# A change to a kernel

A Trainium2 kernel in raw Bass. Each change is traced through the code before it is run; then its result is given, and at the end why.

## The inputs

From the reference program:

~~~python
kernel_name = 'mk_decoder_preln_d1_seqx_r8_9d40ed'
~~~

The reference program's inputs, by name, type and shape:

~~~text
x: float32 [4, 512, 128]
ctx_1024: float32 [4, 77, 128]
L0_attn_w_norm_in: float32 [128]
L0_attn_conv_w: float32 [128, 4]
L0_attn_conv_b: float32 [128]
L0_attn_wq: float32 [128, 512]
L0_attn_wk: float32 [128, 512]
L0_attn_wv: float32 [128, 1024]
L0_attn_w_out: float32 [1024, 128]
L0_attn_w_spike: float32 [128, 512]
L0_attn_w_au: float32 [128, 64]
L0_attn_b_au: float32 [64]
L0_attn_w_ad: float32 [64, 512]
L0_attn_b_ad: float32 [512]
L0_attn_alpha_spike: float32 [1, 8, 64]
L0_attn_w_beta: float32 [128, 8]
L0_attn_b_beta: float32 [8]
L0_attn_beta_spike: float32 [1, 8, 64]
L0_attn_w_hn: float32 [8, 128]
L0_attn_w_u1: float32 [128, 64]
L0_attn_b_u1: float32 [64]
L0_attn_w_u2: float32 [64, 128]
L0_attn_b_u2: float32 [128]
L0_attn_w_ffn: float32 [128]
L0_attn_w_ff1: float32 [128, 512]
L0_attn_w_ff3: float32 [128, 512]
L0_attn_w_ff2: float32 [512, 128]
L0_xattn_Wq: float32 [128, 1024]
L0_xattn_bq: float32 [1024]
L0_xattn_Wk: float32 [128, 1024]
L0_xattn_bk: float32 [1024]
L0_xattn_Wv: float32 [128, 1024]
L0_xattn_bv: float32 [1024]
L0_xattn_Wo: float32 [1024, 128]
L0_xattn_bo: float32 [128]
L0_xattn_ln_gamma: float32 [128]
L0_xattn_ln_beta: float32 [128]
L0_ffn_k0: bool [256, 512]
L0_ffn_k1: bool [512, 512]
L0_ffn_k2: bool [512, 128]
L0_ffn_s0: float32 []
L0_ffn_s1: float32 []
L0_ffn_s2: float32 []
~~~

## The kernel

This version passes the check below. Parts that the changes do not touch are left out, as marked.

~~~python
from contextlib import ExitStack
import concourse.bass as bass
from concourse import mybir
P = 128
F32 = mybir.dt.float32
U32 = mybir.dt.uint32
U8 = mybir.dt.uint8
ACT = mybir.ActivationFunctionType
ALU = mybir.AluOpType
AX = mybir.AxisListType
VEC = {}
_at = 0
# ... lines 13 to 18 left out
NVEC = _at
def decoder_kernel(nc, x, ctx_in, vec_in, wq, wk, w_spike, wv, w_out, w_au, w_ad, w_beta, w_u1, w_u2,
                   w_ff1, w_ff3, w_ff2, Wq, Wk, Wv, Wo, k0, k1, k2, out):
    B, T, D = x.shape
    TOK = B * T
    NT = TOK // P
    DK, DV = 64, 128
    HP = wq.shape[1] // P
    C = 64
    NC = T // C
    LEVELS = 6
# ... lines 30 to 37 left out
    with ctx:
        def sb(name, shape, dt=F32):
            return ctx.enter_context(nc.sbuf_tensor(name, shape, dt))
        def sem(name):
            return ctx.enter_context(nc.semaphore(name))
        banks = ctx.enter_context(nc.psum_tensor("banks", [P, 8 * 512], F32))
        bank = [banks[:, 512 * i:512 * i + 512] for i in range(8)]
        qT = sb("qT", [P, HP, TOK])
        kT = sb("kT", [P, HP, TOK])
        gates = sb("gates", [P, 2, HP, TOK])
        aT, bT = gates[:, 0], gates[:, 1]
        zT = sb("zT", [P, TOK])
        hT = sb("hT", [P, TOK])
# ... lines 51 to 56 left out
        mask = sb("mask", [P, LEVELS, P])
        vec = sb("vec", [P, NVEC])
# ... lines 59 to 73 left out
        def v(name, i=0, rows=P):
            return vec[0:rows, VEC[name][0] + i:VEC[name][0] + i + 1]
# ... lines 76 to 79 left out
        auT_all = region([TOK])
# ... lines 81 to 83 left out
        NQK = 2 * HP
        GROUPS = 4
        ROWS = P // GROUPS
        NPAIR = T // P
        PAIR = T // NPAIR
# ... lines 89 to 100 left out
        sq_buf = region([NQK, T])
        nrm_at = used[0]
        nrm = region([T])
        nrm_e = region([T])
        pick = region([2 * ROWS + 2])
        rr, bh, bz, r2 = [region([NT]) for _ in range(4)]
        prologue_end = used[0]
        mom = sb("mom", [P, 6, NT])
        half = sb("half", [P, NT])
# ... lines 110 to 116 stand in the diff
        def in_pair(t, k):
# ... lines 118 to 123 stand in the diff
            return in_pair(kT[:, k], NPAIR - 2)
        def sig(k):
            return in_pair(qT[:, k % 2], NPAIR - 1)
        conv_diag = in_pair(qT[:, 2], NPAIR - 1)
        def by_batch(ps):
            return ps.rearrange("p (b t) -> p b t", b=B)
        def qk_dst(j, k):
# ... lines 131 to 137 stand in the diff
        sum_done, mean_ok, ss_ok = sem("sum_done"), sem("mean_ok"), sem("ss_ok")
        st, std_ok = sem("st"), sem("std_ok")
        cw_ok, hn_ok, zn_ok = sem("cw_ok"), sem("hn_ok"), sem("zn_ok")
        hn_mm, h0_ok, zn_mm, zT_ok = sem("hn_mm"), sem("h0_ok"), sem("zn_mm"), sem("zT_ok")
        conv_mm, sig_ok, h_ok = sem("conv_mm"), sem("sig_ok"), sem("h_ok")
        sd_mm, sd_ok = sem("sd_mm"), sem("sd_ok")
# ... lines 144 to 146 left out
        bc_mm, qk_ok = sem("bc_mm"), sem("qk_ok")
        charged, fired = sem("charged"), sem("fired")
        NQ_ALL = NQK * NPAIR
        NSD = HP * NPAIR
# ... lines 151 to 157 left out
        def charge(ve, t):
# ... lines 159 to 161 left out
            ve.scalar_tensor_tensor(mem[:, :, t], neg_mem, -0.9, mem[:, :, t], ALU.mult, ALU.add).then_inc(charged, 1)
# ... lines 163 to 174 left out
        spare_at = [HP * TOK]
# ... lines 176 to 178 left out
        beta_ring = spare_region([2, HP, TOK // NC])
        EA = spare_region([3, LEVELS + 1, HP, C])
# ... lines 181 to 185 left out
        Z = region([LEVELS - 1, HP, C])
        X = region([HP, C])
        assert used[0] <= au_at
        used[0] = au_at
        KS = region([2, HP, C])
        tot_two = [[None] + [region([HP, C >> l]) for l in range(1, LEVELS)] for _ in range(2)]
# ... lines 192 to 208 left out
        late_mask = region([LEVELS, W])
# ... lines 210 to 246 left out
        NKQ = LEVELS + 1
        NKS = LEVELS
        NTOT = LEVELS - 1
        NINV = LEVELS - 1
        NX = NINV - 1
        NZERO = 6
        NFOLD = LEVELS + 1
# ... lines 254 to 290 left out
            def at_scan(i):
                return i * QUARTER if HP <= i < GATES else None
            for i in range(-3, ROUNDS + 1):
                body(*[at_round(i + k) for k in (-1, 0, 1, 2, 3)], at_gate(i + 7), at_gate(i + 6),
                     at_scan(i + 11), i + 3 if i < -1 else None)
        with nc.Block() as block:
# ... lines 297 to 305 stand in the diff
                                 (wau_sb, w_au), (wad_sb[0:R], w_ad.rearrange("d (a n) -> d a n", a=HP)),
                                 (wbeta_sb, w_beta),
                                 (wv_sb[:, :, :, :], wv.rearrange("d (a b n) -> d a b n", a=HP, b=2)),
                                 (wu1_sb[:, :], w_u1), (wu2_sb[:, :], w_u2)):
                    sp.dma_start(dst, src).then_inc(w_loaded, 16)
                sp.wait_ge(beta_mm, GATES)
                sp.dma_start(ctx_sb, ctx_in.rearrange("b s d -> s b d")).then_inc(ctx_ld, 16)
                sp.dma_start(wout_sb, w_out.rearrange("(h v) d -> v h d", v=DV)).then_inc(wout_ld, 16)
            @block.gpsimd
            def _(gp):
# ... lines 316 to 331 left out
                def keep_late(l):
                    L = 1 << l
                    late = mask[:, l, :].rearrange("p (j s t) -> p j s t", s=2, t=L)[:, :, 1, :]
                    gp.memset(late, 1.0).then_inc(masks, 1)
                    gp.wait_ge(masks, 2 + 3 * l + 1)
                    keep_block(late, 2 * L, P // (2 * L), L, L, 2 + 3 * l + 1)
                def scales(first, n, done):
                    cols = slice(first * B, (first + n) * B)
                    gp.wait_ge(mean_ok, first + n)
                    gp.wait_ge(ss_ok, first + n)
                    gp.tensor_scalar(spread_eps[:, cols], square_sum[:, cols], 1.0 / D, 1e-5, ALU.mult, ALU.add)\
                        .then_inc(st, 1)
                    gp.wait_ge(st, done + 1)
                    gp.tensor_tensor(inv_std[:, cols], spread_eps[:, cols], half[:, cols], ALU.pow).then_inc(st, 1)
                    gp.wait_ge(st, done + 2)
                    gp.tensor_tensor(total[:, cols], square_sum[:, cols], inv_std[:, cols], ALU.mult).then_inc(st, 1)
                    gp.wait_ge(st, done + 3)
                    gp.tensor_tensor(total[:, cols], total[:, cols], inv_std[:, cols], ALU.mult).then_inc(st, 1)
                    gp.wait_ge(st, done + 4)
                    gp.tensor_scalar(spread_eps[:, cols], total[:, cols], 1.0 / D, 1e-6, ALU.mult, ALU.add)\
                        .then_inc(st, 1)
                    gp.wait_ge(st, done + 5)
                    gp.tensor_tensor(r2[:, cols], spread_eps[:, cols], half[:, cols], ALU.pow).then_inc(st, 1)
                    gp.wait_ge(st, done + 6)
                    gp.tensor_tensor(rr[:, cols], inv_std[:, cols], r2[:, cols], ALU.mult).then_inc(st, 1)
                    gp.wait_ge(st, done + 7)
# ... lines 358 to 367 stand in the diff
                gp.memset(auT_all[R:P], 0.0).then_inc(padded, 1)
                gp.wait_ge(padded, 2)
                scales(1, NPAIR - 1, 7)
                gp.memset(pick, 0.0).then_inc(pick_ok, 1)
                gp.wait_ge(pick_ok, 1)
                for par in range(2):
# ... lines 374 to 382 left out
                gp.wait_ge(h_ok, NPAIR)
                gp.memset(Z, 0.0).then_inc(zeroed, 1)
                gp.wait_ge(ss_mm, 2 * NPAIR)
# ... lines 386 to 388 left out
                def keys(n):
# ... lines 390 to 392 left out
                    gp.wait_ge(qk_ok, NQK * (n.c // 2 + 1))
# ... lines 394 to 413 left out
                def root(n):
                    gp.wait_ge(o_sq, n.it + 1)
                    gp.tensor_tensor(ms[:, 0, :], ms[:, 0, :], ms[:, 3, :], ALU.add).then_inc(ms_ok, 1)
                    gp.wait_ge(ms_ok, n.it + 1)
                    gp.tensor_tensor(ms[:, 1, :], ms[:, 0, :], ms[:, 2, :], ALU.pow).then_inc(rr_ok, 1)
                def body(prev, cur, nxt, aft, aft2, gate, gate_old, scan, ramp):
                    if prev:
                        root(prev)
                    if aft2:
                        keys(aft2)
                        products(aft2)
                rounds(body)
            @block.vector
# ... lines 427 to 433 stand in the diff
                    ve.wait_ge(sig_ok, k + 1)
                    ve.scalar_tensor_tensor(in_pair(hT[:, :], k), by_batch(bank[k % 2]), v("conv_b"), sig(k), ALU.add, ALU.mult)\
                        .then_inc(h_ok, 1)
                def keep_au(k):
                    ve.wait_ge(au_sg, k + 1)
                    ve.scalar_tensor_tensor(in_pair(auT, k), by_batch(bank[AU_BANK][0:R, :]), v("b_au", 0, R),
                                            by_batch(au_sig[:, k % 2]), ALU.add, ALU.mult).then_inc(au_ok, 1)
# ... lines 441 to 445 left out
                def invert(n):
# ... lines 447 to 449 left out
                    ve.tensor_scalar(nrm_e, nrm, 1e-6, None, ALU.add).then_inc(nrm_add, 1)
                    ve.wait_ge(nrm_add, n + 1)
                    ve.reciprocal(nrm_e, nrm_e).then_inc(nrm_inv, 1)
                def scale(k, j):
                    ve.wait_ge(bc_mm, 2 * k + j // GROUPS + 1)
                    ve.wait_ge(raw_ok, k * NQK + j + 1)
                    ve.tensor_tensor(qk_dst(j, k), qk_dst(j, k), by_batch(bank[spread_bank(k, j % GROUPS)]), ALU.mult)\
                        .then_inc(qk_ok, 1)
                def four_scales(k, h):
                    for g in range(GROUPS):
                        scale(k, GROUPS * h + g)
# ... lines 461 to 466 left out
                def scale_query(n):
                    ve.tensor_tensor(KQ[:, n.four, 1], qT[:, :, n.tok], aT[:, :, n.tok], ALU.mult).then_inc(kq_ok, 1)
                def prefix(n, l):
                    ve.wait_ge(lvl_mm, n.it * LEVELS + l + 1)
# ... lines 471 to 481 left out
                def suffix(n, l):
                    first = first_half(KS[:, n.two], l)
                    ve.wait_ge(lvl_mm, n.it * LEVELS + l + 1)
# ... lines 485 to 491 left out
                    ve.tensor_tensor(first, first, by, ALU.mult).then_inc(ks_ok, 1)
                def diagonal(n):
# ... lines 494 to 496 left out
                    ve.tensor_tensor(EA[:, n.three, LEVELS], diag_out, eye.unsqueeze(1).broadcast_to([P, HP, C]), ALU.mult)\
                        .then_inc(aq_ok, 1)
                    ve.wait_ge(aq_ok, n.it + 1)
                def keep(n, l):
                    late = late_mask[:, l].rearrange("p (j t) -> p j t", t=1 << l).bitcast(U32).unsqueeze(1).unsqueeze(1)\
                        .broadcast_to([P, 2, HP, W >> l, 1 << l])
                    pair = EA[:, n.three].rearrange("p e a t -> p e (a t)")[:, l:LEVELS + 1:LEVELS - l]
                    kept = pair.rearrange("p x (a j s t) -> p x a j s t", a=HP, s=2, t=1 << l)[:, :, :, :, 1]
                    if l:
                        ve.wait_ge(e_ok, n.it * LEVELS + l)
                    ve.copy_predicated(kept, late, level_out(l).rearrange("p a x j t -> p x a j t")).then_inc(e_ok, 1)
                def add_x(n, l):
                    ve.wait_ge(x_mm, n.it * NX + l)
                    at_ = first_half(X, l)
                    ve.tensor_tensor(at_, at_, packed(psZX, l), ALU.add).then_inc(x_ok, 1)
                def add_xt(n, l):
                    ve.wait_ge(xt_mm, n.it * NINV + l)
                    at_ = second_half(XT[:, n.two], l)
                    ve.tensor_tensor(at_, at_, packed(psXT, l), ALU.add).then_inc(xt_ok, 1)
                def update(n, half):
# ... lines 517 to 519 left out
                    ve.tensor_tensor(state[:, n.b, heads, :], state[:, n.b, heads, :], value_out[:, heads], ALU.add)\
# ... lines 521 to 527 left out
                def drive(g):
# ... lines 529 to 532 left out
                    ve.scalar_tensor_tensor(zal, spk[:, g.two], v("alpha_spike", g.hp), psG[:, 0:B * C],
                                            ALU.mult, ALU.add).then_inc(zal_ok, 1)
# ... lines 535 to 554 left out
                def body(prev, cur, nxt, aft, aft2, gate, gate_old, scan, ramp):
                    for l in range(1, NINV + 1):
                        h = 6 * (l - 1)
                        if ramp == 0 and l != 3:
                            four_scales(1 + l // 4, (l % 4) // 2 if l < 4 else l - 4)
                        if ramp == 1 and l < 3:
# ... lines 561 to 595 left out
                        suffix(aft2, 0)
                    spike(scan, 6 * NINV + 1)
                    if aft2:
                        diagonal(aft2)
                        keep(aft2, 0)
                    if cur and cur.it == ROUNDS - 2:
                        scale_out()
# ... lines 603 to 609 stand in the diff
                for hp in range(HP):
                    ve.tensor_scalar(bspike_bd[:, hp, :], bdones[:, :], v("beta_spike", hp), None, ALU.mult)\
                        .then_inc(gate_w, 1)
                ve.wait_ge(masks, 2 + 3 * LEVELS)
                for l in range(LEVELS):
                    halves = mask[:, l, :].rearrange("p (x j s t) -> p x j s t", x=2, s=2, t=1 << l)[:, :, :, 1, :]
                    ve.tensor_tensor(late_mask[:, l].rearrange("p (j t) -> p j t", t=1 << l), halves[:, 0], halves[:, 1],
                                     ALU.add).then_inc(folded, 1)
                ve.wait_ge(eye_ok, 1)
                ve.tensor_tensor(eye, ident[:, 0:C], ident[:, C:2 * C], ALU.add).then_inc(folded, 1)
                ve.wait_ge(folded, NFOLD)
                first = [Gate(g) for g in range(HP)]
# ... lines 622 to 637 left out
                spikes(first[0])
                invert(0)
                drive(first[0])
                spikes(first[1])
                done = scan_to(2, done)
                alpha(first[0])
                for j in range(3):
                    scale(0, j)
                done = scan_to(1, done)
                beta(first[0])
                scale(0, 3)
                done = scan_to(2, done)
                drive(first[1])
                spikes(first[2])
                done = scan_to(2, done)
                alpha(first[1])
                for j in range(4, 7):
                    scale(0, j)
                done = scan_to(1, done)
                beta(first[1])
                scale(0, 7)
                done = scan_to(2, done)
                drive(first[2])
                spikes(first[3])
                done = scan_to(2, done)
                alpha(first[2])
                done = scan_to(5, done)
                beta(first[2])
                done = scan_to(4, done)
                drive(first[3])
                done = scan_to(2, done)
                alpha(first[3])
# ... lines 670 to 673 left out
            def _(pe):
                def turn_in(k):
                    pe.wait_ge(hn_ok, k + 1)
                    if k >= 2:
                        pe.wait_ge(h0_ok, k - 1)
                    for b in range(B):
                        last = pe.transpose(bank[6 + k % 2][:, b * PAIR:(b + 1) * PAIR], hn(k)[:, b], ident[:, :])
# ... lines 681 to 687 stand in the diff
                        last = pe.transpose(bank[6 + k % 2][:, b * PAIR:(b + 1) * PAIR], zn(k)[:, b], ident[:, :])
                    last.then_inc(zn_mm, 1)
                def convolve(k):
                    pe.wait_ge(h0_ok, k + 1)
                    if k == 0:
                        pe.wait_ge(consts, 6)
                        pe.wait_ge(cw_ok, PAD + 1)
                    if k >= 2:
                        pe.wait_ge(h_ok, k - 1)
                    for j in range(PAD + 1):
                        last = pe.matmul(bank[k % 2][:, :], conv_diag[:, j, :], h0T[:, :, k * PAIR + j:k * PAIR + j + PAIR],
                                         start=j == 0, stop=j == PAD)
                    last.then_inc(conv_mm, 1)
                def drive_in(n):
# ... lines 702 to 707 stand in the diff
                        .then_inc(sd_mm, 1)
                def gate_in(k):
                    pe.wait_ge(h_ok, k + 1)
                    pe.wait_ge(sd_ok, HP)
                    if k:
                        pe.wait_ge(au_ok, k)
                    pe.matmul(bank[AU_BANK][0:R, :], wau_sb[:, :], in_pair(hT[:, :], k), start=True, stop=True).then_inc(au_mm, 1)
                def project(n, count=1):
                    for m in range(n, n + count):
                        k, j = m // NQK, m % NQK
                        if m < 2:
                            pe.wait_ge(sd_ok, m + 1)
                        else:
                            pe.wait_ge(sq_ok, m - 1)
                        pe.wait_ge(h_ok, k + 1)
                        pe.matmul(bank[project_bank(m)][:, :], (wq_sb if j < HP else wk_sb)[:, j % HP, :], in_pair(hT[:, :], k),
                                  start=True, stop=True).then_inc(qk_mm, 1)
                def sum_squares(k, h):
                    pe.wait_ge(sq_ok, k * NQK + GROUPS * h + GROUPS)
# ... lines 727 to 731 left out
                    at = ROWS - norm_row(k, h)
                    for g, rows in enumerate(group_rows):
                        last = pe.matmul(bank[SS_BANK][rows, :], pick[:, at:at + ROWS], sq_buf[:, GROUPS * h + g, :],
                                         start=k <= 1 and h == 0, stop=k in (0, NPAIR - 1) and h == 1, skip_group_check=True)
                    last.then_inc(ss_mm, 1)
                def spread_norm(k, h):
# ... lines 738 to 745 stand in the diff
                        pe.wait_ge(qk_ok, k * NQK + GROUPS * h)
                    at = DK * norm_row(k, h)
                    for g, rows in enumerate(group_rows):
                        last = pe.matmul(bank[spread_bank(k, g)][:, :], spread[rows, at:at + 2 * DK],
                                         nrm_e[rows, :], start=True, stop=True)
                    last.then_inc(bc_mm, 1)
                def level(n, l):
                    if n.it == 0 and l == 0:
# ... lines 754 to 756 left out
                        pe.wait_ge(sd_ok, NSD)
                        pe.wait_ge(qk_ok, NQK)
# ... lines 759 to 763 left out
                    if n.it or l:
                        pe.wait_ge(e_ok, n.it * LEVELS + l)
                    if l == 0:
                        for head in crossed:
                            (rows, hp), (to, a) = from_head(*head), to_time(*head)
                            pe.matmul(diag_out[to, a], KS[rows, n.two, hp], qT[rows, hp, n.tok],
# ... lines 770 to 776 left out
                def turn_start(n):
                    if n.it == 0:
                        pe.wait_ge(sd_ok, NSD)
# ... lines 780 to 794 left out
                def make_z(n, l):
                    pe.wait_ge(e_ok, n.it * LEVELS + l + 1)
                    if n.it == 0 and l == 1:
                        pe.wait_ge(qk_ok, NQ_ALL)
# ... lines 799 to 802 left out
                    for hp in range(HP):
                        for rows in head_rows:
                            last = pe.matmul(packed(psZX, l)[rows, hp], EA[rows, n.three, l, hp], first_half(X, l)[rows, hp],
# ... lines 806 to 861 left out
                def spike_sums(g):
                    pe.wait_ge(spk_ok, g.n + 1)
                    if g.n == 0:
                        pe.wait_ge(au_ok, NPAIR)
                        pe.wait_ge(padded, 2)
                    if g.n:
                        pe.wait_ge(beta_ok, g.n)
                    pe.matmul(psG[:, 0:B * C], wad_sb[:, g.hp, :], g.tokens(auT_all), start=True, stop=True)
                    pe.matmul(psG[:, B * C:2 * B * C], bdones[:, :], spk[:, g.two], start=True, stop=True)\
                        .then_inc(ab_mm, 1)
                def beta_sums(g):
                    pe.wait_ge(alpha_ok, g.n + 1)
                    if g.n == 0:
                        pe.wait_ge(gate_w, 1 + HP)
                    pe.matmul(psG[:, 0:B * C], wbeta_rep[:, g.hp].rearrange("p a b -> p (a b)"), g.tokens(hT[:, :]),
                              start=True, stop=False, skip_group_check=True)
                    pe.matmul(psG[:, 0:B * C], bspike_bd[:, g.hp, :], spk[:, g.two],
                              start=False, stop=True, skip_group_check=True).then_inc(beta_mm, 1)
                def read_chunk(n):
                    pe.wait_ge(e_ok, (n.it + 1) * LEVELS)
                    pe.wait_ge(o_old, n.it + 1)
                    pe.wait_ge(u_ok, n.it + 1)
                    for hp in range(HP):
                        for rows in head_rows:
                            last = pe.matmul(o_out[rows, hp], EA[rows, n.three, LEVELS, hp], U[rows, hp, :],
# ... lines 887 to 896 left out
                def turn_out(n):
                    pe.wait_ge(on_ok, n.it + 1)
                    for a in range(HP):
                        last = pe.transpose(turned[:, a, :], On[:, a, :], ident[:, :])
                    last.then_inc(yout_mm, 1)
                def body(prev, cur, nxt, aft, aft2, gate, gate_old, scan, ramp):
# ... lines 903 to 908 stand in the diff
                            make_z(nxt, l)
                        if l == 1 and gate_old:
                            beta_sums(gate_old)
                        if l == 2 and nxt:
                            turn_ks(nxt)
                        if cur:
# ... lines 915 to 932 left out
                        if l == 3 and gate:
                            spike_sums(gate)
                    if aft:
                        turn_start(aft)
                    if cur:
                        read_chunk(cur)
                    if aft2:
# ... lines 940 to 949 stand in the diff
                gate_in(0)
                project(0, 2)
                turn_in(1)
                convolve(1)
                project(2, 2)
                turn_in(2)
                gate_in(1)
                convolve(2)
                project(4, 2)
                turn_in(3)
                convolve(3)
                gate_in(2)
                project(6, 2)
# ... lines 963 to 990 stand in the diff
                project(30, 2)
# ... lines 992 to 999 stand in the diff
                def square_rows(k):
# ... lines 1001 to 1012 stand in the diff
                    ac.wait_ge(folded, NFOLD)
                    for g, rows in enumerate(group_rows):
                        last = ac.copy(spread[rows].rearrange("p (r d) -> p r d", d=DK),
                                       ident[rows, ROWS * g:ROWS * g + NROW].unsqueeze(2).broadcast_to([ROWS, NROW, DK]))
                    last.then_inc(spread_ok, 1)
                def normal(k):
# ... lines 1019 to 1031 stand in the diff
                    ac.wait_ge(hn_mm, k + 1)
                    ac.activation(in_pair_padded(k), by_batch(bank[6 + k % 2]), ACT.Copy, scale=v("w_norm")).then_inc(h0_ok, 1)
                def in_pair_padded(k):
                    return h0T[:, :, PAD + k * PAIR:PAD + (k + 1) * PAIR]
                def keep_z(k):
                    ac.wait_ge(zn_mm, k + 1)
                    ac.copy(in_pair(zT[:, :], k), by_batch(bank[6 + k % 2])).then_inc(zT_ok, 1)
                def soft_conv(k):
                    ac.wait_ge(conv_mm, k + 1)
                    if k >= 2:
                        ac.wait_ge(h_ok, k - 1)
                    ac.activation(sig(k), by_batch(bank[k % 2]), ACT.Sigmoid, bias=v("conv_b")).then_inc(sig_ok, 1)
                def keep_drive(n):
                    ac.wait_ge(sd_mm, n + 1)
                    ac.mul(in_pair(aT[:, n % HP], n // HP), by_batch(bank[drive_bank(n)]), 2.0).then_inc(sd_ok, 1)
                def soft_au(k):
                    ac.wait_ge(au_mm, k + 1)
                    if k >= 2:
                        ac.wait_ge(au_ok, k - 1)
                    ac.activation(au_sig[:, k % 2], bank[AU_BANK][0:R, :], ACT.Sigmoid, bias=v("b_au", 0, R)).then_inc(au_sg, 1)
                def keep_qk(n, count=1):
# ... lines 1053 to 1059 stand in the diff
                            ac.wait_ge(ss_mm, 2 * (k - 1) + j // GROUPS + 1)
                        ac.activation(sq_buf[:, j, :], bank[project_bank(m)][:, :], ACT.Square).then_inc(sq_ok, 1)
                def norm_root(n):
                    ac.wait_ge(ss_mm, (2, 2 * NPAIR)[n])
                    if n:
                        ac.wait_ge(nrm_add, n)
                    ac.activation(nrm, bank[SS_BANK][:, :], ACT.Sqrt).then_inc(nrm_ok, 1)
# ... lines 1067 to 1069 left out
                def start_xt(n):
# ... lines 1071 to 1073 left out
                    ac.wait_ge(e_ok, n.it * LEVELS + 1)
# ... lines 1075 to 1077 left out
                def copy_start(n):
                    ac.wait_ge(x0_mm, n.it + 1)
                    ac.copy(X, x0_out).then_inc(x0_ok, 1)
# ... lines 1081 to 1083 left out
                def fade(n):
                    ac.wait_ge(dec_ok, n.it + 1)
                    ac.wait_ge(o_old, n.it + 1)
                    for hp in range(HP):
                        last = ac.activation(state[:, n.b, hp, :], state[:, n.b, hp, :], ACT.Copy,
                                             scale=decay[:, n.b, hp:hp + 1])
# ... lines 1090 to 1096 left out
                def square(n, a):
# ... lines 1098 to 1102 left out
                    done = ac.activation(On[:, a, :], o_out[:, a], ACT.Square, scale=DV ** -0.5,
# ... lines 1104 to 1106 left out
                def normalise(n):
                    ac.wait_ge(rr_ok, n.it + 1)
                    for a in range(HP):
                        last = ac.activation(On[:, a, :], o_out[:, a], ACT.Copy, scale=ms[:, 1, a:a + 1])
                    last.then_inc(on_ok, 1)
                def soft_alpha(g):
                    ac.wait_ge(zal_ok, g.n + 1)
                    if g.n:
                        ac.wait_ge(alpha_ok, g.n)
                    ac.activation(al0, zal, ACT.Sigmoid, bias=v("b_ad", g.hp)).then_inc(al0_ok, 1)
                def soft_beta(g):
                    ac.wait_ge(beta_mm, g.n + 1)
                    if g.n:
                        ac.wait_ge(beta_ok, g.n)
                    ac.activation(be0, psG[:, 0:B * C], ACT.Sigmoid, bias=v("b_beta", g.hp)).then_inc(be0_ok, 1)
                def keep_out(n):
                    ac.wait_ge(yout_mm, n.it + 1)
                    for par, dst in enumerate((qT, kT)):
                        ac.copy(dst[:, :, n.tok].rearrange("p (x s) t -> p s x t", s=2),
                                turned[:, 2 * par:2 * par + 2].rearrange("p s (x t) -> p s x t", x=2))\
# ... lines 1127 to 1132 stand in the diff
                            soft_beta(gate_old)
                        if l == 1 and prev:
                            square(prev, 0)
                            square(prev, 1)
                        if l == 2 and nxt:
                            keep_ks(nxt)
# ... lines 1139 to 1153 left out
                        if l == 5 and gate:
                            soft_alpha(gate)
                    if aft:
                        copy_start(aft)
                first = [Gate(g) for g in range(HP)]
                ac.wait_ge(consts, 2)
                ac.activation(nrm[:, 0:1], half[:, 0:1], ACT.Sigmoid)
                square_rows(0)
                square_rows(1)
                square_rows(2)
                taps()
# ... lines 1165 to 1170 stand in the diff
                    keep_drive(n)
                normal(1)
                soft_au(0)
                keep_qk(0, 2)
                keep_h0(1)
                normal(2)
                soft_conv(1)
                keep_qk(2, 2)
                keep_h0(2)
                normal(3)
                soft_au(1)
                soft_conv(2)
                keep_qk(4, 2)
                keep_h0(3)
                soft_conv(3)
# ... lines 1186 to 1217 stand in the diff
        late_at, used[0] = [0], rows_start
        def late_region(shape):
            return region(shape, late, late_at)
        wff1_sb = late_region([FT * P])
        wff3_sb = late_region([FT * P])
        wff2_sb = late_region([FT, D])
# ... lines 1224 to 1235 left out
        NTB = T // P
# ... lines 1237 to 1246 left out
        sq, cen, gate, y1, n0, x1, n1 = [region([T]) for _ in range(7)]
        y_t = region([T])
        sga, sgb, x2, n3 = [late_region([T]) for _ in range(4)]
# ... lines 1250 to 1260 left out
        def H1(b):
            return qT[:, :, row(b)]
# ... lines 1263 to 1273 left out
        ff2_mm, x1_ok, x_in = sem("ff2_mm"), sem("x1_ok"), sem("x_in")
# ... lines 1275 to 1287 left out
        with nc.Block() as block:
            @block.sync
            def _(sp):
                for dst, src in ((wff1_sb, w_ff1), (wff3_sb, w_ff3),
# ... lines 1292 to 1298 left out
                    sp.dma_start(dst, src).then_inc(tw, 16)
                out_v = out.rearrange("b t d -> (b t) d").rearrange("(b n p) d -> b p n d", p=P, n=NTB)
                x_v = x.rearrange("b t d -> (b t) d").rearrange("(b n p) d -> b p n d", p=P, n=NTB)
                sp.dma_start(x_nat, x_v[0]).then_inc(x_in, 16)
                def store(b):
                    sp.wait_ge(row_out, b + 1)
                    sp.dma_start(out_v[b], y_t.rearrange("p (n d) -> p n d", n=NTB)).then_inc(kept, 16)
                for b in range(B):
                    if b + 1 < B:
                        sp.wait_ge(x1_ok, b + 1)
                        sp.dma_start(x_nat, x_v[b + 1]).then_inc(x_in, 16)
# ... lines 1310 to 1312 left out
                sp.wait_ge(kept, 16 * B)
            @block.gpsimd
            def _(gp):
                gp.memset(KB, 0.0).then_inc(kb_zero, 1)
                gp.wait_ge(tw, TW_SIGN)
                gp.tensor_scalar(w0_sb, k0_sb, 2.0, -1.0, ALU.mult, ALU.add).then_inc(signs, 1)
                gp.tensor_scalar(w1_sb, k1_sb, 2.0, -1.0, ALU.mult, ALU.add).then_inc(signs, 1)
                gp.tensor_scalar(w2_sb, k2_sb, 2.0, -1.0, ALU.mult, ALU.add).then_inc(signs, 1)
# ... lines 1321 to 1341 left out
            def _(pe):
# ... lines 1343 to 1365 left out
                def front_out(b, heads):
                    for h in heads:
                        last = pe.matmul(bank[4][:, :], wout_sb[:, h, :], (qT, kT)[h % 2][:, h // 2, row(b)],
# ... lines 1369 to 1399 left out
                def feed_forward(b):
# ... lines 1401 to 1415 left out
                    pe.wait_ge(x_in, b * 16 + 16)
# ... lines 1417 to 1482 left out
                def turn_over(n, ps):
                    for _ in range(n):
# ... lines 1485 to 1598 left out
            def _(ac):
                def square(src, b, k):
                    if b or k:
                        ac.wait_ge(n_mm, b * NORMS + k)
                    ac.activation(sq, src, ACT.Square).then_inc(n_sq, 1)
# ... lines 1604 to 1612 left out
                def front_sig(b):
                    ac.wait_ge(u1_mm, b + 1)
                    ac.activation(u1_gate, bank[5][0:R, :], ACT.Sigmoid, bias=v("b_u1", 0, R)).then_inc(u1_sig, 1)
                def front_gate(b):
# ... lines 1617 to 1619 left out
                    ac.activation(gate, bank[5][:, :], ACT.Sigmoid, bias=v("b_u2")).then_inc(gate_ok, 1)
                def keep_first(b, f):
                    ac.wait_ge(h1_mm, b * F2 + f + 1)
                    ac.activation(H1(b)[:, f, :], bank[(6, 7, 0, 1)[f]][:, :], ACT.Relu, scale=s0x2).then_inc(h1_ok, 1)
                def keep_second(b, f):
                    ac.wait_ge(h2_mm, b * F2 + f + 1)
                    ac.activation(H2(b)[:, f, :], bank[3 if f else 1][:, :], ACT.Relu, scale=s1x2).then_inc(h2_ok, 1)
# ... lines 1627 to 1634 left out
                def keep_keys(b):
                    ac.wait_ge(kb_mm, b + 1)
                    for j in range(2):
                        for par in range(2):
                            rows = slice(DK * par, DK * par + DK)
                            for a in range(4):
                                last = ac.activation(KB[rows, 4 * j + a, par, :],
                                                     bank[j][rows, a * S:(a + 1) * S], ACT.Identity,
                                                     bias=vec[rows, VEC["bk"][0] + 4 * j + a:VEC["bk"][0] + 4 * j + a + 1])
# ... lines 1644 to 1648 left out
                def exponent(b, n):
                    ac.wait_ge(sub_done, (b * NTB + n) * 3 + 3)
                    ac.activation(PR[:, n % 2], PR[:, n % 2], ACT.Exp, scale=DK ** -0.5).then_inc(exp_ok, 1)
# ... lines 1652 to 1658 left out
                def keep_weighed(b, n):
                    ac.wait_ge(weigh_mm, b * NTB + n + 1)
                    for j in range(2 if n + 1 < NTB else 1):
                        for a in range(4):
                            last = ac.activation(XO[:, 4 * j + a, n * P:(n + 1) * P],
                                                 (bank[2], bank[7])[j][:, a * P:(a + 1) * P], ACT.Identity,
                                                 bias=v("bv", 4 * j + a))
# ... lines 1666 to 1672 left out
                for b in range(B + 1):
# ... lines 1674 to 1700 left out
                    if now:
# ... lines 1702 to 1704 left out
                        for a in range(XP):
                            ac.wait_ge(q2_mm, b * XP + a + 1)
                            ac.activation(Q2[:, a, :], bank[4 + a % 3][:, :], ACT.Identity, bias=v("bq", a)).then_inc(q2_ok, 1)
# ... lines 1708 to 1728 left out
            def _(ve):
                def factors(b, k):
                    ve.wait_ge(n_mm, b * NORMS + k + 1)
                    ve.tensor_scalar(stat[:, 0], bank[3][:, 0:NTB], EPS[k], None, ALU.add).then_inc(n_eps, 1)
# ... lines 1733 to 1735 left out
                def front_act(b):
                    ve.wait_ge(u1_sig, b + 1)
                    ve.scalar_tensor_tensor(u1_act, bank[5][0:R, :], v("b_u1", 0, R), u1_gate,
                                            ALU.add, ALU.mult).then_inc(u1_ok, 1)
                def front_y1(b):
# ... lines 1741 to 1744 left out
                    ve.tensor_tensor(y1, gate, zT[:, row(b)], ALU.add).then_inc(y1_ok, 1)
                def add_attention(b):
                    ve.wait_ge(wo_mm, b + 1)
                    ve.scalar_tensor_tensor(ao, bank[0][:, :], v("bo"), n1, ALU.add, ALU.add).then_inc(wo_ok, 1)
                def after_attention(b):
# ... lines 1750 to 1755 left out
                    ve.scalar_tensor_tensor(x2, n2, v("ln_beta"), x1, ALU.add, ALU.add).then_inc(x2_ok, 1)
                    factors(b, 3)
                    ve.tensor_tensor(n3, cen, bank[3][:, :], ALU.mult).then_inc(n_out, 1)
                def feed_forward(b):
# ... lines 1760 to 1768 left out
                    ve.tensor_tensor(x1, y1, bank[0][:, :], ALU.add).then_inc(x1_ok, 1)
                    factors(b, 1)
                    ve.tensor_tensor(n1, cen, bank[3][:, :], ALU.mult).then_inc(n_out, 1)
                def less_max(b, n):
# ... lines 1773 to 1775 left out
                    for j, (a0, na) in enumerate(NP3):
# ... lines 1777 to 1779 left out
                        ve.tensor_reduce(smx[:, n % 2, 0, heads], ps, AX.X, ALU.max).then_inc(mx_ok, 1)
# ... lines 1781 to 1784 left out
                def inverse_sum(b, n):
                    i = b * NTB + n
                    ve.wait_ge(exp_ok, i + 1)
                    ve.tensor_reduce(smx[:, n % 2, 1, :], PR[:, n % 2], AX.X, ALU.add).then_inc(sum_ok, 1)
# ... lines 1789 to 1797 left out
                def keep_weighed_late(b):
                    ve.wait_ge(weigh_mm, (b + 1) * NTB)
                    for a in range(4):
                        last = ve.tensor_scalar(XO[:, 4 + a, (NTB - 1) * P:], bank[7][:, a * P:(a + 1) * P],
                                                v("bv", 4 + a), None, ALU.add)
                    last.then_inc(xo_late, 1)
                def keep_y(b):
                    ve.wait_ge(h3_mm, b + 1)
                    ve.scalar_tensor_tensor(sga, bank[3][:, :], v("s2"), x2, ALU.mult, ALU.add).then_inc(y_ok, 1)
# ... lines 1807 to 1854 left out
def kernel(**inputs):
# ... lines 1856 to 1859 left out
    arrays = {"x": a["x"], "ctx": a["ctx_1024"], "vec": pack_vectors(a, np)}
# ... lines 1861 to 1874 left out
~~~

## The check

Each version is built for the chip and then run in the instruction-level simulator with its race detector on. The run must end, and the outputs must be finite and agree with the reference within bounds. A version can fail by a data race, a semaphore race, a deadlock, NaN or inf, wrong values, a read of memory that it has not written, or a refusal by the build. The simulator fills memory that was never written with NaN and refuses most reads of bytes that still belong to an earlier tile.

## Change 1, to the kernel above

~~~diff
--- before.py
+++ after.py
@@ -110,7 +110,6 @@
         total, neg_mean, square_sum, spread_eps, inv_std = [mom[:, i, :] for i in (0, 1, 2, 3, 5)]
         neg_mem = mom[:, 4, 0:HP * B]
         mem = aT.rearrange("p a (b t) -> p (a b) t", b=B)
-        xn = bT.rearrange("p a t -> p (a t)")[:, 0:TOK].rearrange("p (n d) -> p n d", n=NT)
         NROW = 4 * (NPAIR - 1)
         spread = mask[:, :, :].rearrange("p l t -> p (l t)")
         assert NROW * DK == LEVELS * P
@@ -118,6 +117,8 @@
             return t.rearrange("p (b t) -> p b t", b=B)[:, :, k * PAIR:(k + 1) * PAIR]
         def of_pair(t, k):
             return t[:, k * B:(k + 1) * B]
+        def x_in(k):
+            return in_pair(qT[:, k], NPAIR - 2)
         def hn(k):
             return in_pair(kT[:, k], NPAIR - 1)
         def zn(k):
@@ -131,7 +132,7 @@
             return in_pair((qT if j < HP else kT)[:, j % HP], k)
         def norm_row(k, h):
             return 2 * (2 * (k % (NPAIR - 1)) + h)
-        w_loaded = sem("w_loaded")
+        w_loaded, vec_in_ok = sem("w_loaded"), sem("vec_in_ok")
         x_loaded = [sem(f"x_loaded{k}") for k in range(NPAIR)]
         consts, eye_ok, padded, gate_w = sem("consts"), sem("eye_ok"), sem("padded"), sem("gate_w")
         masks, pick_ok, spread_ok = sem("masks"), sem("pick_ok"), sem("spread_ok")
@@ -297,9 +298,10 @@
             @block.sync
             def _(sp):
                 x_v = x.rearrange("b (k p) d -> k p b d", p=P)
-                for k in range(NPAIR):
-                    sp.dma_start(of_pair(xn, k), x_v[k]).then_inc(x_loaded[k], 16)
-                sp.dma_start(vec[:, :], vec_in).then_inc(w_loaded, 16)
+                sp.dma_start(x_in(0), x_v[0]).then_inc(x_loaded[0], 16)
+                sp.dma_start(vec[:, :], vec_in).then_inc(vec_in_ok, 16)
+                for k in range(1, NPAIR):
+                    sp.dma_start(x_in(k), x_v[k]).then_inc(x_loaded[k], 16)
                 for dst, src in ((wsp_sb, w_spike.rearrange("d (a n) -> d a n", a=HP)),
                                  (wq_sb, wq.rearrange("d (a n) -> d a n", a=HP)),
                                  (wk_sb, wk.rearrange("d (a n) -> d a n", a=HP)),
@@ -358,10 +360,9 @@
                     gp.tensor_tensor(bh[:, cols], neg_mean[:, cols], rr[:, cols], ALU.mult).then_inc(std_ok, 1)
                     gp.tensor_tensor(bz[:, cols], neg_mean[:, cols], inv_std[:, cols], ALU.mult).then_inc(std_ok, 1)
                 keep_block(bdones[:, :].rearrange("p (a t) -> p a t", a=2), C, 2, C, C, 0)
-                for l in range(LEVELS - 1):
+                scales(0, 1, 0)
+                for l in range(LEVELS):
                     keep_late(l)
-                scales(0, 1, 0)
-                keep_late(LEVELS - 1)
                 gp.wait_ge(masks, 2 + 3 * LEVELS)
                 gp.memset(wad_sb[R:P], 0.0).then_inc(padded, 1)
                 gp.wait_ge(padded, 1)
@@ -427,7 +428,7 @@
             def _(ve):
                 def row_sums(k):
                     ve.wait_ge(x_loaded[k], 16)
-                    ve.tensor_reduce(of_pair(total, k), of_pair(xn, k), AX.X, ALU.add).then_inc(sum_done, 1)
+                    ve.tensor_reduce(of_pair(total, k), x_in(k), AX.X, ALU.add).then_inc(sum_done, 1)
                     ve.wait_ge(sum_done, k + 1)
                     ve.tensor_scalar(of_pair(neg_mean, k), of_pair(total, k), -1.0 / D, None, ALU.mult).then_inc(mean_ok, 1)
                 def keep_h(k):
@@ -603,7 +604,8 @@
                 for k in range(NPAIR):
                     row_sums(k)
                 ve.memset(neg_mem, 0.0).then_inc(fired, 1)
-                ve.wait_ge(w_loaded, 16 * 10)
+                ve.wait_ge(vec_in_ok, 16)
+                ve.wait_ge(w_loaded, 16 * 9)
                 ve.tensor_copy(wbeta_rep, wbeta_sb.rearrange("p (a b) -> p a b", b=2).unsqueeze(3)
                                .broadcast_to([P, HP, 2, DK])).then_inc(gate_w, 1)
                 ve.wait_ge(masks, 2)
@@ -681,7 +683,7 @@
                     last.then_inc(hn_mm, 1)
                 def turn_z(k):
                     pe.wait_ge(zn_ok, k + 1)
-                    pe.wait_ge(h0_ok, NPAIR)
+                    pe.wait_ge(qk_ok, NQK)
                     if k >= 2:
                         pe.wait_ge(zT_ok, k - 1)
                     for b in range(B):
@@ -702,6 +704,7 @@
                     pe.wait_ge(h_ok, n // HP + 1)
                     if n >= HP:
                         pe.wait_ge(qk_ok, NQK)
+                        pe.wait_ge(zT_ok, NPAIR)
                         if n >= HP + 2:
                             pe.wait_ge(sd_ok, n - 1)
                     pe.matmul(bank[drive_bank(n)][:, :], wsp_sb[:, n % HP, :], in_pair(hT[:, :], n // HP), start=True, stop=True)\
@@ -738,8 +741,10 @@
                     pe.wait_ge(nrm_inv, 1 + (k > 0))
                     if k == 0:
                         pe.wait_ge(spread_ok, 1)
+                        pe.wait_ge(h0_ok, NPAIR)
+                        pe.wait_ge(h_ok, NPAIR)
+                    else:
                         pe.wait_ge(zT_ok, NPAIR)
-                        pe.wait_ge(h_ok, NPAIR)
                     pe.wait_ge(nrm_ok, 1 + (k > 0))
                     pe.wait_ge(sq_ok, NQ_ALL if k else NQK)
                     if k or h:
@@ -903,6 +908,8 @@
                     for l in range(1, NINV + 1):
                         if ramp == 0 and l != 3:
                             spread_norm(1 + l // 4, (l % 4) // 2 if l < 4 else l - 4)
+                            drive_in(2 * HP + 2 * (l - 1 - l // 4))
+                            drive_in(2 * HP + 2 * (l - 1 - l // 4) + 1)
                         if ramp == 1 and l < 3:
                             spread_norm(3, l - 1)
                         if nxt:
@@ -940,10 +947,10 @@
                         level(aft2, 0)
                 first = [Gate(g) for g in range(HP)]
                 pe.wait_ge(eye_ok, 1)
-                for _ in range(9):
+                for _ in range(7):
                     pe.matmul(bank[0][:, :], ident[:, :], ident[:, :].unsqueeze(1).broadcast_to([P, B, P]), start=True, stop=True)
                 turn_in(0)
-                pe.wait_ge(w_loaded, 16 * 10)
+                pe.wait_ge(w_loaded, 16 * 9)
                 convolve(0)
                 for n in range(HP):
                     drive_in(n)
@@ -963,28 +970,29 @@
                 sum_squares(0, 0)
                 gate_in(3)
                 sum_squares(0, 1)
-                for k in range(NPAIR):
-                    turn_z(k)
-                project(8, 4)
+                project(8, 2)
                 spike_sums(first[0])
+                project(10, 1)
                 spread_norm(0, 0)
-                project(12, 1)
                 beta_sums(first[0])
-                project(13, 2)
+                project(11, 2)
                 spike_sums(first[1])
                 spread_norm(0, 1)
-                project(15, 1)
+                project(13, 1)
+                beta_sums(first[1])
                 sum_squares(1, 0)
-                beta_sums(first[1])
+                project(14, 2)
+                spike_sums(first[2])
+                turn_z(0)
+                turn_z(1)
+                beta_sums(first[2])
                 sum_squares(1, 1)
-                project(16, 2)
-                spike_sums(first[2])
-                project(18, 2)
-                beta_sums(first[2])
-                project(20, 3)
+                turn_z(2)
+                turn_z(3)
                 spike_sums(first[3])
+                project(16, 5)
                 sum_squares(2, 0)
-                project(23, 2)
+                project(21, 4)
                 sum_squares(2, 1)
                 project(25, 5)
                 sum_squares(3, 0)
@@ -992,8 +1000,8 @@
                 drive_in(HP)
                 drive_in(HP + 1)
                 sum_squares(3, 1)
-                for n in range(HP + 2, NSD):
-                    drive_in(n)
+                drive_in(HP + 2)
+                drive_in(HP + 3)
                 rounds(body)
             @block.scalar
             def _(ac):
@@ -1001,12 +1009,12 @@
                     ac.wait_ge(mean_ok, k + 1)
                     for b in range(B):
                         col = slice(k * B + b, k * B + b + 1)
-                        last = ac.activation(hn(k)[:, b], of_pair(xn, k)[:, b], ACT.Square, bias=neg_mean[:, col],
+                        last = ac.activation(hn(k)[:, b], x_in(k)[:, b], ACT.Square, bias=neg_mean[:, col],
                                              accum_out=square_sum[:, col])
                     last.then_inc(ss_ok, 1)
                 def taps():
                     ac.wait_ge(eye_ok, 1)
-                    ac.wait_ge(w_loaded, 16 * 10)
+                    ac.wait_ge(vec_in_ok, 16)
                     for j in range(PAD + 1):
                         ac.activation(conv_diag[:, j, :], ident[:, :], ACT.Copy, scale=v("conv_w", j)).then_inc(cw_ok, 1)
                 def stairs():
@@ -1019,13 +1027,13 @@
                     ac.wait_ge(std_ok, 2 if k == 0 else 4)
                     for b in range(B):
                         col = slice(k * B + b, k * B + b + 1)
-                        last = ac.activation(hn(k)[:, b], of_pair(xn, k)[:, b], ACT.Identity, bias=bh[:, col], scale=rr[:, col])
+                        last = ac.activation(hn(k)[:, b], x_in(k)[:, b], ACT.Identity, bias=bh[:, col], scale=rr[:, col])
                     last.then_inc(hn_ok, 1)
                 def centred(k):
                     ac.wait_ge(std_ok, 2 if k == 0 else 4)
                     for b in range(B):
                         col = slice(k * B + b, k * B + b + 1)
-                        last = ac.activation(zn(k)[:, b], of_pair(xn, k)[:, b], ACT.Identity, bias=bz[:, col],
+                        last = ac.activation(zn(k)[:, b], x_in(k)[:, b], ACT.Identity, bias=bz[:, col],
                                              scale=inv_std[:, col])
                     last.then_inc(zn_ok, 1)
                 def keep_h0(k):
@@ -1053,7 +1061,7 @@
                     for m in range(n, n + count):
                         k, j = m // NQK, m % NQK
                         ac.wait_ge(qk_mm, m + 1)
-                        if k and j >= HP:
+                        if k >= 2 and j >= HP:
                             ac.wait_ge(zn_mm, NPAIR)
                         ac.copy(qk_dst(j, k), by_batch(bank[project_bank(m)])).then_inc(raw_ok, 1)
                         if k:
@@ -1127,6 +1135,9 @@
                             .then_inc(yout_ok, 1)
                 def body(prev, cur, nxt, aft, aft2, gate, gate_old, scan, ramp):
                     for l in range(1, NINV + 1):
+                        if ramp == 0 and l != 3:
+                            keep_drive(2 * HP + 2 * (l - 1 - l // 4))
+                            keep_drive(2 * HP + 2 * (l - 1 - l // 4) + 1)
                         if nxt:
                             copy_z(nxt, l)
                         if l == 1 and gate_old:
@@ -1165,6 +1176,7 @@
                 normal(0)
                 square_rows(3)
                 keep_h0(0)
+                centred(0)
                 stairs()
                 soft_conv(0)
                 for n in range(HP):
@@ -1186,32 +1198,29 @@
                 soft_au(2)
                 keep_qk(6, 2)
                 soft_au(3)
+                centred(1)
                 norm_root(0)
-                centred(0)
-                centred(1)
+                keep_qk(8, 2)
+                soft_alpha(first[0])
+                keep_qk(10, 1)
+                soft_beta(first[0])
+                keep_qk(11, 2)
+                soft_alpha(first[1])
+                keep_qk(13, 1)
+                soft_beta(first[1])
+                keep_qk(14, 2)
+                soft_alpha(first[2])
+                centred(2)
                 keep_z(0)
-                centred(2)
+                soft_beta(first[2])
+                centred(3)
                 keep_z(1)
-                centred(3)
                 keep_z(2)
+                soft_alpha(first[3])
                 keep_z(3)
-                keep_qk(8, 4)
-                soft_alpha(first[0])
-                keep_qk(12, 1)
-                soft_beta(first[0])
-                keep_qk(13, 2)
-                soft_alpha(first[1])
-                keep_qk(15, 1)
-                soft_beta(first[1])
-                keep_qk(16, 2)
-                soft_alpha(first[2])
-                keep_qk(18, 2)
-                soft_beta(first[2])
-                keep_qk(20, 3)
-                soft_alpha(first[3])
-                keep_qk(23, 9)
+                keep_qk(16, 16)
                 norm_root(1)
-                for n in range(HP, NSD):
+                for n in range(HP, 2 * HP):
                     keep_drive(n)
                 rounds(body)
         late = gates[:, :, :, :].rearrange("p g a t -> p (g a t)")
~~~

### Trace

1. The diff, hunk by hunk.
   - `xn` (a view of bT) goes; `x_in(k)` = `in_pair(qT[:, k], NPAIR - 2)` comes.
   - New semaphore `vec_in_ok`; the order of the sync loads changes, and `w_loaded` loses one load.
   - GpSimd: `scales(0, 1, 0)` moves in front of all `keep_late`.
   - Vector: `row_sums` reads x_in; the weight wait becomes two waits.
   - PE: `turn_z` waits `qk_ok` instead of `h0_ok`; `drive_in` adds `zT_ok`; `spread_norm` changes its k == 0 waits; drives 8..15 go into ramp 0; there are 7 warm-up matmuls; the prologue is reordered.
   - ACT: `square_rows`, `normal` and `centred` read x_in; `taps` waits `vec_in_ok`; `keep_qk` waits `zn_mm` only for k >= 2; `keep_drive` 8..15 go into ramp 0; the prologue is reordered.

2. Sizes. Projections reach m = 31 with NQK = 2*HP, and the alternation fits HP = 4, NQK = 8, NPAIR = 4, PAIR = 128, B = 4. NSD = 16, NQ_ALL = 32. One pair of a head is [P, 4, 128], the shape of the old `of_pair(xn, k)`, so the reduction over X still gives [P, 4]. The DMA keeps partitions as dim 0 on both sides.

3. Who else uses the x_in bytes, qT heads 0..3, pair 2? `sig` and `conv_diag` are in qT pair 3; `hn` and `zn` are in kT pairs 3 and 2. `qk_dst(j, k)` reaches qT pair 2 at m = 16..19. Could `keep_qk(16, ...)` overwrite x before `centred(3)` has read it? It waits `qk_mm` 17; `project(16, 5)` is behind `turn_z(3)` in the PE queue, and that waited `zn_ok` 4, raised by centred(3). Vector's reads end before `mean_ok`, which ACT waited for. The overwrite is ordered by completions and not merely by ACT queue order.

4. Is the narrower `if k >= 2 and j >= HP` enough? At k = 1, m = 12..15 write kT pair 1, where neither zn nor hn lies. At k = 2, m = 20 writes kT pair 2, which is zn, and still waits `zn_mm` 4. At k = 3 the target is hn; turn_in(3) feeds h0, the convolution and `h_ok` 4, on which project(24) depends. No unordered overwrite.

5. Loads. Nine remain on `w_loaded`: wsp, wq, wk, wau, wad, wbeta, wv, wu1, wu2; 9 * 16 = 144 matches both visible waits, all loads together. The Trainium skill's DMA page warns that a shared count below the total proves nothing about one load. vec now has its own semaphore and the full 16 is awaited. `taps` waits it before ACT's first `v(...)`, and Vector waits it before `v("beta_spike", hp)`. Left-out lines with another `w_loaded` wait cannot be judged.

6. GpSimd order. `scales(0, 1, 0)` waits `mean_ok` 1 and `ss_ok` 1. These come from row_sums(0), which waits only x, and square_rows(0), which waits consts and mean. Neither needs the level masks. `keep_late` keeps its counts 2 + 3*l, and `st` still goes 0..7 and then on from 7. ACT's `stairs` waits folded, which needs masks 20; GpSimd reaches that without ACT's later work. No cycle.

7. A name: `x_in` is later rebound by `ff2_mm, x1_ok, x_in = sem(...)` in the same function. All callers of the function are in the first `nc.Block()`, which closes before the rebinding. Nothing printed calls it afterwards.

8. Prologue deadlock, first trips. project(8) needs `sq_ok` 7 and project(9) needs 8; both come from pair 0. ACT does keep_qk(8, 2) before soft_alpha(first[0]), so project(10) (`sq_ok` 9) runs. spread_norm(0,0) gives `bc_mm` 1, and beta_sums(0) needs `alpha_ok` 1, which precedes scale(0,0) on Vector. project(12) needs `sq_ok` 11 from keep_qk(10, 1), ahead of soft_beta(0). spread_norm(0,1) needs `qk_ok` 4, given by scale(0,3) after beta(0).

9. Middle trip. sum_squares(1,0) needs `sq_ok` 12, and keep_qk(11, 2) gives 13. project(15) needs 14 from keep_qk(13, 1). turn_z(0) needs `qk_ok` 8; scale(0,7) follows beta(1), whose soft_beta(1) and beta_sums(1) precede it. ACT then does centred(2), keep_z(0) (`zn_mm` 1), soft_beta(2). PE issues turn_z(0), turn_z(1), beta_sums(2); zn 0 and 1 were centred earlier. turn_z(3) needs `zn_ok` 4, from centred(3) after soft_beta(2), and `zT_ok` 2. spike_sums(3) follows, freeing soft_alpha(3). The loop is not closed.

10. Last trip. project(18) needs `sq_ok` 17; keep_qk(16) needs `ss_mm` 3, from sum_squares(1,0). m = 24 needs `ss_mm` 5, from sum_squares(2,0), itself behind `sq_ok` 20. norm_root(1) needs `ss_mm` 8, and sum_squares(3,1) comes before drive_in(6), which waits `sd_ok` 5. All are met.

11. Banks 6 and 7. Does removing the `h0_ok` wait in turn_z expose h0's reads? spread_norm(0,0), earlier on PE, now waits `h0_ok` 4. If spread 0 uses these banks, turn_z waits `qk_ok` 8, after scale has read them. Later spreads and drives n >= 4 wait `zT_ok` 4, so keep_z's reads are covered.

12. Ramp 0 (i = -3). l = 1, 2, 4, 5 give l - 1 - l//4 = 0, 1, 2, 3, so drives 8..15, once each; ACT uses the same formula. drive_in(8) needs `sd_ok` 7, given in the prologue; drive_in(10) needs 9 from keep_drive(8) at ACT's l = 1. `level(aft2, 0)` waits `sd_ok` 16 after the l loop. The old code let spread_norm(1,0) run with no wait on pending keep_drive reads, so drive and late spread banks had to be disjoint to pass; the map itself is left out.

13. Does Vector read drives too soon? at_scan(8) starts ramp 0; with four gates per 64-step chunk QUARTER would be 16, so t = 128, pair 1, drives 4..7. Pairs 2 and 3 are scanned only later, at i = 5 and beyond, after `level` needed 16. The wait inside `charge` is left out. keep_drive in the ramp writes aT pairs 2 and 3, disjoint from the scan's pair 1.

14. Weighing. No fault follows from the printed lines. The riskiest new access is keep_qk's overwrite of x in qT pair 2, closed by turn_z(3)'s `zn_ok` wait ahead of project(16). What remains uncertain is the left-out bank map, wsp_sb's lifetime and `charge`. The forecast is a pass.

Verdict before the run: it passes the check (chance of passing: 80 in 100).

### Result

The version passed the check. It also gave the right result on a Trainium2 chip.

## Why change 1 passed

A near version deadlocked:

~~~text
DeadlockException: Deadlock detected!
simulate(): machine quiescent with 10 timeline(s) still parked — deadlock:
  Core 0: PE waits for ACT, ACT waits for PE.
  Core 0: PE is stuck at I-6415 (Matmult, kernel.py:710): sd_ok (Sem129) is 4 and must be >= 5. ACT I-16495 (Activation, kernel.py:1052) would add 1, but comes 3 instructions after I-16492, where ACT is stuck; 11 more instructions would add to it.
  Core 0: ACT is stuck at I-16492 (EventSemaphore, just before kernel.py:1072): ss_mm (Sem136) is 7 and must be >= 8. PE I-6425 (Matmult, kernel.py:737) would add 1, but comes 7 instructions after I-6415, where PE is stuck.
[cut]
~~~

From that version to this one:

~~~diff
--- before.py
+++ after.py
@@ -998,7 +998,9 @@
                 sum_squares(3, 0)
                 project(30, 2)
-                for n in range(HP, 2 * HP):
-                    drive_in(n)
+                drive_in(HP)
+                drive_in(HP + 1)
                 sum_squares(3, 1)
+                drive_in(HP + 2)
+                drive_in(HP + 3)
                 rounds(body)
             @block.scalar
~~~

The easiest place to break is the end of the PE prologue. `drive_in(n)` for n >= HP + 2 carries `pe.wait_ge(sd_ok, n - 1)`, so `drive_in(HP + 2)`, with HP = 4, needs `sd_ok` 5. That count comes from `keep_drive(4)`, which ACT issues only after `norm_root(1)`, and `norm_root(1)` waits `ss_mm` 8. The eighth `ss_mm` comes from `sum_squares(3, 1)`.

The passing version issues `sum_squares(3, 1)` between `drive_in(HP + 1)` and `drive_in(HP + 2)`. Drives 4 and 5 have no `sd_ok` wait inside `drive_in`, so PE reaches it.

The near version ran all of `range(HP, 2 * HP)` first. Its message gives that cycle: PE at I-6415 has `sd_ok` 4 and needs 5; ACT at I-16492 has `ss_mm` 7 and needs 8; the increment at I-6425 stands 7 instructions behind the stuck matmul. The 11 further increments it mentions fit `keep_drive(5)` to `keep_drive(15)`.

The rule comes from the code and the message: a wait must not stand in an engine's program ahead of the increment that, through another engine, it depends on.

The trace in hindsight. The forecast was right. Step 10 decided it: "sum_squares(3,1) comes before drive_in(6), which waits `sd_ok` 5" is exactly the order whose loss deadlocks the near version. The counts recompute: `ss_mm` 3, 5 and 8, `sq_ok` 17 and 20, drives 8..15 once each, nine loads for 144. Step 11 rested on an assumed bank use, step 12 on the left-out bank map, and step 13 on a guessed QUARTER and on the left-out wait in `charge`. The pass settles for the simulator that no left-out `w_loaded` wait, bank use or scan wait breaks this order; the chip run gave the right result as well.

To carry over. When work is moved between two engines' prologues, take each wait near the seam and follow its count through the other engine's program order. Check that the increment it finally needs is not issued behind the wait itself.
